# A change to a kernel

A Trainium2 kernel in raw Bass. Each change is traced through the code before it is run; then its result is given, and at the end why.

## The inputs

From the reference program:

~~~python
kernel_name = 'mk_decoder_postln_d1_seqx_r8_32a30b'
~~~

The reference program's inputs, by name, type and shape:

~~~text
x: float32 [16, 64, 256]
ctx_2048: float32 [16, 64, 256]
L0_attn_Wq: float32 [256, 1536]
L0_attn_Wk: float32 [256, 1536]
L0_attn_Wv: float32 [256, 384]
L0_attn_Wb: float32 [256, 12]
L0_attn_Wa: float32 [256, 12]
L0_attn_Wg: float32 [256, 384]
L0_attn_Wo: float32 [384, 256]
L0_attn_conv_wq: float32 [1536, 4]
L0_attn_conv_wk: float32 [1536, 4]
L0_attn_conv_wv: float32 [384, 4]
L0_attn_A_log: float32 [12]
L0_attn_dt_bias: float32 [12]
L0_attn_norm_w: float32 [32]
L0_xattn_ln_w: float32 [256]
L0_xattn_ln_b: float32 [256]
L0_xattn_wq: float32 [2048, 256]
L0_xattn_wq_scale: float32 []
L0_xattn_q_in_scale: float32 [256]
L0_xattn_wqx: float32 [2048, 256]
L0_xattn_wqx_scale: float32 []
L0_xattn_qx_in_scale: float32 [256]
L0_xattn_wk: float32 [1024, 256]
L0_xattn_wk_scale: float32 []
L0_xattn_k_in_scale: float32 [256]
L0_xattn_wv: float32 [1024, 256]
L0_xattn_wv_scale: float32 []
L0_xattn_v_in_scale: float32 [256]
L0_xattn_w_kv_x: float32 [2048, 256]
L0_xattn_qln_w: float32 [128]
L0_xattn_qln_b: float32 [128]
L0_xattn_kln_w: float32 [128]
L0_xattn_kln_b: float32 [128]
L0_xattn_qxln_w: float32 [128]
L0_xattn_qxln_b: float32 [128]
L0_xattn_kxln_w: float32 [128]
L0_xattn_kxln_b: float32 [128]
L0_xattn_wproj: float32 [256, 4096]
L0_xattn_proj_w_scale: float32 []
L0_xattn_proj_in_scale: float32 []
L0_xattn_proj_smooth: float32 [4096]
L0_ffn_gate_w: float32 [8, 256]
L0_ffn_expert_fc1: float32 [8, 176, 256]
L0_ffn_expert_fc2: float32 [8, 176, 256]
L0_ffn_expert_proj: float32 [8, 256, 176]
L0_ffn_shared_fc1: float32 [704, 256]
L0_ffn_shared_fc2: float32 [704, 256]
L0_ffn_shared_proj: float32 [256, 704]
L0_ffn_shared_gate_w: float32 [1, 256]
~~~

## The kernel

This version passes the check below. Parts that the changes do not touch are left out, as marked.

~~~python
from contextlib import ExitStack
from itertools import chain
import numpy as np
import concourse.bass as bass
from concourse import mybir
F32 = mybir.dt.float32
F16 = mybir.dt.float16
BF16 = mybir.dt.bfloat16
U16 = mybir.dt.uint16
U32 = mybir.dt.uint32
ALU = mybir.AluOpType
ACT = mybir.ActivationFunctionType
AX = mybir.AxisListType
P = 128
T = 64
D = 256
KT = D // P
# ... lines 18 to 21 left out
HV = H * DV
NPAIR = H // 2
CH1 = 24 + 2 * H * P + 2 * HV
WS = 64.0
# ... lines 26 to 34 left out
class Tile:
    def __init__(self, off, reg=None, stride=2):
        self.off, self.reg, self.stride = off, reg, stride
# ... lines 38 to 40 left out
    def before(self, n=1):
# ... lines 42 to 48 left out
class Signal:
    def __init__(self, sem, per):
        self.sem, self.per = sem, per
    def wait(self, eng, t, k):
        if t.exists:
            eng.wait_ge(self.sem, t.value(self.per, k))
    def count(self, eng, t, k):
# ... lines 56 to 59 left out
        return eng.snap(reg, min_val=0)
class Chain:
    def __init__(self, eng, sem):
        self.eng, self.sem, self.n = eng, sem, 0
    def __call__(self, ins):
        self.n += 1
        ins.then_inc(self.sem, 1)
        self.eng.wait_ge(self.sem, self.n)
class TileChain:
    def __init__(self, eng, sem):
        self.eng, self.sem, self.per, self.n, self.t = eng, sem, 0, 0, None
# ... lines 71 to 78 left out
    def wait(self, n=None):
        self.eng.wait_ge(self.sem, self.t.value(self.per, self.n if n is None else n))
# ... lines 81 to 101 left out
class WeightCut:
    NSLOT = 4
    def __init__(self, nc, ctx, io):
        def sb(name, shape):
            return ctx.enter_context(nc.sbuf_tensor(name, [P] + shape, F32))
        def sem(name):
            return ctx.enter_context(nc.semaphore(name))
        self.io = io
        chunk = KT * 512
        halves = UN * 4 * chunk // 2
        self.region = sb("region", [self.NSLOT * chunk + 2 * halves])
        at = self.NSLOT * chunk
        self.raw = self.region[:, 0:at].rearrange("p (s k n) -> p s k n", k=KT, n=512)
        self.w2h, self.w2l = (
            self.region[:, at + i * halves:at + (i + 1) * halves].bitcast(F16).rearrange(
                "p (u c k n) -> p u c k n", u=UN, c=4, k=KT) for i in range(2))
        self.wmean = sb("wmean", [self.NSLOT, 8])
        self.prm = sb("prm", [12 + 8 + 6 + 32])
        self.insc = self.prm[:, 4:12]
        self.order = [("w", u, c) for u in range(UN) for c in range(4)] + [("ctx", k, 0) for k in range(2)] + \
                     [("wp", k, 0) for k in range(8)]
        self.prm_loaded = sem("prm_loaded")
        self.loaded = [sem(f"raw_loaded{i}") for i in range(self.NSLOT)]
        self.scaled, self.summed, self.mean_done = sem("w_scaled"), sem("w_summed"), sem("w_mean")
        self.centered, self.high_done, self.low_done = sem("w_centered"), sem("w_hi"), sem("w_lo")
# ... lines 127 to 136 left out
    def count(self, kind, n):
# ... lines 138 to 140 left out
    def wait_loaded(self, eng, n):
        eng.wait_ge(self.loaded[n % self.NSLOT], 16 * (n // self.NSLOT + 1))
    def load(self, sp, n):
        what, a, b = self.order[n]
        if n >= self.NSLOT:
            last = self.order[n - self.NSLOT][0]
            sp.wait_ge(self.high_done if last == "wp" else self.low_done, n - self.NSLOT + 1)
        dst = self.slot(n)
        if what == "w":
            src = self.io["w2"].rearrange("(k p) n -> p k n", p=P)[:, :, a * CH2 + b * 512:a * CH2 + (b + 1) * 512]
        elif what == "ctx":
            src = self.io["ctxT"].rearrange("(k p) n -> p k n", p=P)[:, :, a * 512:(a + 1) * 512]
        else:
            src = self.io["wproj"].rearrange("(n p) c -> p n c", p=P)[:, a * 4:(a + 1) * 4, :]
            dst = dst.rearrange("p k n -> p (k n)").rearrange("p (n c) -> p n c", c=D)
        sp.dma_start(dst, src).then_inc(self.loaded[n % self.NSLOT], 16)
# ... lines 157 to 165 left out
    def mean(self, v, n):
        if not self.is_centered(n):
            return
        if self.is_scaled(n):
            v.wait_ge(self.scaled, self.count(self.is_scaled, n))
# ... lines 171 to 173 left out
        v.tensor_reduce(means, self.slot(n).rearrange("p k (h d) -> p (k h) d", d=P), AX.X, ALU.add).then_inc(self.summed, 1)
        v.wait_ge(self.summed, self.count(self.is_centered, n))
        v.tensor_scalar(means, means, -1.0 / P, None, ALU.mult).then_inc(self.mean_done, 1)
    def center(self, pool, n):
        if self.is_centered(n):
            heads = self.slot(n).rearrange("p k (h d) -> p (k h) d", d=P)
            pool.wait_ge(self.mean_done, self.count(self.is_centered, n))
            pool.tensor_tensor(heads, heads, over(self.wmean[:, n % self.NSLOT], 2, [P, 8, P]), ALU.add).then_inc(self.centered, 1)
    def high(self, act, n, dst):
        src = self.slot(n)
        if self.order[n][0] == "wp":
            src = src.rearrange("p k n -> p (k n)")
        if self.is_scaled(n):
            act.wait_ge(self.scaled, self.count(self.is_scaled, n))
        if self.is_centered(n):
            act.wait_ge(self.centered, self.count(self.is_centered, n))
        act.activation(dst, src, ACT.Copy, scale=self.scale_of(n)).then_inc(self.high_done, 1)
    def low(self, v, n, high, dst):
        v.wait_ge(self.high_done, n + 1)
        v.scalar_tensor_tensor(dst, self.slot(n), self.scale_of(n), high, ALU.mult, ALU.subtract).then_inc(self.low_done, 1)
    def act_step(self, act, n):
        if n + 1 < EARLY:
            self.by_input(act, n + 1)
        _, u, c = self.order[n]
        self.high(act, n, self.w2h[:, u, c])
    def dve_step(self, v, n):
        if n + 1 < EARLY:
            self.mean(v, n + 1)
        _, u, c = self.order[n]
        self.low(v, n, self.w2h[:, u, c], self.w2l[:, u, c])
def stage1(nc, io, X, cut):
    with ExitStack() as ctx:
        def sb(name, shape, dt=F32):
            return ctx.enter_context(nc.sbuf_tensor(name, [P] + shape, dt))
        def pb(name):
            return ctx.enter_context(nc.psum_tensor(name, [P, 512], F32))
        def sem(name):
            return ctx.enter_context(nc.semaphore(name))
        def sig(name, per):
            return Signal(sem(name), per)
        def part(start, words):
            return cut.region[:, start:start + words], start + words
# ... lines 216 to 223 left out
        wo32 = sb("wo32", [3, D])
        woh = sb("woh", [3, D], F16)
        wol = sb("wol", [3, D], F16)
# ... lines 227 to 270 left out
        on = sb("on", [HV])
        onh = sb("onh", [3, P], F16)
        onl = sb("onl", [3, P], F16)
        y = sb("y", [D])
        st = sb("st", [6])
        mv = sb("mv", [2])
        rs = sb("rs", [1])
# ... lines 278 to 294 left out
        pch, ptile, pend = sem("pool_setup"), sem("pool_tile"), sem("pool_end")
        proj_ready = sig("proj_ready", 7)
        gg_ready, gg_done = sig("gg_ready", 1), sig("gg_done", 1)
        tap_done, conv_done, summed, silu_done = sig("tap_done", 7), sig("conv_done", 7), sig("conv_summed", 7), sig("silu_done", 7)
        sq_done = sig("sq_done", 6)
        gram_ready, gram_used, norm_ready = sig("gram_ready", 6), sig("gram_used", 6), sig("norm_ready", 6)
        n2_done, bp_done, rn_done = sig("n2_done", 1), sig("bp_done", 1), sig("rn_done", 1)
        vt_ready, v_done = sig("vt_ready", 1), sig("v_done", 1)
        u_scaled, u_masked = sig("u_scaled", 2), sig("u_masked", 2)
        ud_stored, ue_loaded = sig("ud_stored", 16 * NBLK), sig("ue_loaded", 32)
        y_done, yd_stored, xf_loaded = sig("y_done", 1), sig("yd_stored", 32), sig("xf_loaded", 16 * NBLK)
        sol_ready, sol_used = sig("sol_ready", SOLVE), sig("sol_used", SOLVE - 1)
        sqo_done, ms_done, rr_done = sig("sqo_done", 1), sig("ms_done", 1), sig("rr_done", 1)
        gsn_done, on_done, onT_ready = sig("gsn_done", 1), sig("on_done", 1), sig("onT_ready", 1)
        onh_done, onl_done, wo_ready = sig("onh_done", 1), sig("onl_done", 1), sig("wo_ready", 1)
        res_done, mv_done, rs_done, x1_done = sig("res_done", 1), sig("mv_done", 1), sig("rs_done", 1), sig("x1_done", 1)
        def unit_cols(u):
            return 24 + 512 * u
        GG = 24 + 512 * NPAIR + HV
        with nc.Block() as block:
            @block.sync
            def _(sp):
                sp.dma_start(xT32[:], io["xT"].rearrange("(k p) n -> p k n", p=P)).then_inc(s_x, 16)
                w1 = io["w1"].rearrange("(k p) n -> p k n", p=P)
                for i in range(NW):
                    sp.dma_start(w32[:, :, wcut[i]:wcut[i + 1]], w1[:, :, wcut[i]:wcut[i + 1]]).then_inc(s_w[i], 16)
                    if i == 0:
                        sp.dma_start(consts[:], io["consts"]).then_inc(s_c, 16)
                        for dst, src in ((eyes[:].rearrange("p a b -> p (a b)"), "eyes"), (cw[:], "convw"), (dtb[:], "dtb"),
                                         (alog[:], "alog"), (normw[:], "normw")):
                            sp.dma_start(dst, io[src]).then_inc(s_c, 16)
                sp.dma_start(X[:], io["x"].rearrange("(t p) d -> p t d", p=P)).then_inc(s_X, 16)
                sp.dma_start(wo32[:], io["wo"].rearrange("(k p) n -> p k n", p=P)).then_inc(s_wo, 16)
                sp.dma_start(cut.prm[:], io["prm2"]).then_inc(cut.prm_loaded, 16)
                def back(t, while_eliminated=(), while_stored=()):
# ... lines 330 to 332 left out
                    scaled, ue_read, stored, y_before, y_now, xf_before, yd_now, sol_before = (
                        (s.sem, s.count(sp, n, k)) if n.exists else None for s, n, k in waits)
# ... lines 335 to 347 left out
                    for n in while_eliminated:
                        cut.load(sp, n)
# ... lines 350 to 355 left out
                    for n in while_stored:
                        cut.load(sp, n)
# ... lines 358 to 366 left out
                def front(t, tb, tf):
                    if t is not None and t.reg is None and t.off == NT - 1:
                        sp.wait_ge(s_wh, NW + 1)
                        sp.wait_ge(s_wl, NW + 1)
                        for n in range(cut.NSLOT):
                            cut.load(sp, n)
                    if tb is not None and t is None:
                        back(tb, range(cut.NSLOT, 7), range(7, 8))
                        for n in range(8, EARLY):
                            cut.load(sp, n)
# ... lines 377 to 383 left out
            def _(pe):
# ... lines 385 to 392 left out
                for t in range(NT):
                    tok = slice(t * P, (t + 1) * P)
# ... lines 395 to 459 left out
                def solve(t, k):
                    q = t.parity
                    if k == 1:
                        xf_loaded.wait(pe, t, 16 * NBLK)
                        v_done.wait(pe, t, 1)
                        res_done.wait(pe, t.before(), 1)
# ... lines 466 to 516 left out
            def _(act):
                act.wait_ge(s_x, 16)
                act.activation(xh[:], xT32[:], ACT.Copy).then_inc(s_xh, 1)
                for i in range(NW):
                    act.wait_ge(s_w[i], 16)
                    act.activation(wh[:, :, wcut[i]:wcut[i + 1]], w32[:, :, wcut[i]:wcut[i + 1]], ACT.Copy,
                                   scale=WS).then_inc(s_wh, 1)
# ... lines 524 to 531 left out
                act.activation(woh[:], wo32[:], ACT.Copy, scale=WS).then_inc(s_wh, 1)
# ... lines 533 to 545 left out
                def silu(t, u):
                    summed.wait(act, t, u + 1)
                    if u < 6:
                        (gram_ready.wait(act, t, u - 1) if u >= 2 else gram_ready.wait(act, t.before(), 5 + u))
                        (sq_done.wait(act, t, u - 1) if u >= 2 else sq_done.wait(act, t.before(), 5 + u))
                        act.activation(kq[:, u % 2].rearrange("p a b n -> p (a b n)"),
                                       acc[:, u % 2].rearrange("p c n -> p (c n)"), ACT.Silu,
                                       scale=1 / WS).then_inc(silu_done.sem, 1)
                    else:
                        vt_ready.wait(act, t.before(), 1)
                        act.activation(vT[:], acc[:, u % 2, 0:3, :], ACT.Silu, scale=1 / WS).then_inc(silu_done.sem, 1)
# ... lines 557 to 560 left out
                def gate(t):
                    gg_ready.wait(act, t, 1)
                    on_done.wait(act, t.before(2), 1)
                    act.activation(gs[:, t.parity, :], proj[1][:, 0:HV], ACT.Silu, scale=1 / WS).then_inc(gg_done.sem, 1)
# ... lines 565 to 598 left out
            def _(pool):
# ... lines 600 to 614 left out
                def scale_u(tb):
# ... lines 616 to 618 left out
                    rs_done.wait(pool, tb.before(2), 1)
# ... lines 620 to 645 left out
                def deviation(tf):
                    mv_done.wait(pool, tf, 1)
                    ec(pool.tensor_tensor(rs[:], mv[:, 1:2], epsc[:, 0:1], ALU.add))
                    pool.tensor_tensor(rs[:], rs[:], mhalf[:, 0:1], ALU.pow).then_inc(rs_done.sem, 1)
# ... lines 650 to 699 left out
            def _(v):
                ch = Chain(v, dch)
                v.wait_ge(s_xh, 1)
                v.tensor_tensor(xl[:], xT32[:], xh[:], ALU.subtract).then_inc(s_xl, 1)
                def w_low(i):
                    v.wait_ge(s_wh, i + 1)
                    c = slice(wcut[i], wcut[i + 1])
                    v.scalar_tensor_tensor(wl[:, :, c], w32[:, :, c], WS, wh[:, :, c], ALU.mult,
                                           ALU.subtract).then_inc(s_wl, 1)
# ... lines 709 to 738 left out
                v.scalar_tensor_tensor(wol[:], wo32[:], WS, woh[:], ALU.mult, ALU.subtract).then_inc(s_wl, 1)
# ... lines 740 to 748 left out
                def conv(t, u):
# ... lines 750 to 752 left out
                    for tap in range(1, 3):
                        for c in range(n):
                            if tap > 1:
                                cc.wait(marks[c])
                            src = proj[u % 2][:, c * P:(c + 1) * P].rearrange("p (b t) -> p b t", b=2)[:, :, 0:T - tap]
                            dst = acc[:, u % 2, c, :].rearrange("p (b t) -> p b t", b=2)[:, :, tap:T]
                            i = v.scalar_tensor_tensor(dst, src, cw[:, 4 * u + c, 3 - tap:4 - tap], dst, ALU.mult, ALU.add)
# ... lines 760 to 764 left out
                def gram_use(t, u):
# ... lines 766 to 769 left out
                    for b in range(2):
                        r = slice(b * T, (b + 1) * T)
                        for a in range(2):
                            src = gram[u % 2][r, :].rearrange("p (h a n) -> p h a n", h=2, a=2)[:, :, a, r]
                            i = v.tensor_tensor(UP[r, q, 2 * u:2 * u + 2, a, r], src,
# ... lines 775 to 794 left out
                def eliminate(t, s0, s1):
# ... lines 796 to 800 left out
                    for s in range(s0, s1):
# ... lines 802 to 807 left out
                        i = v.tensor_tensor(Yn[0:2 * YP, 0:n, s + 1:], Yn[0:2 * YP, 0:n, s + 1:], Yt[0:2 * YP, 0:n, 0:m],
                                            ALU.subtract)
# ... lines 810 to 814 left out
                def sol_use(t, k):
                    sol_ready.wait(v, t, k)
                    q = t.parity
                    src, dst = sol[k % 2][:, 0:HV], w[:, (k + 1) % 2]
                    if k == SOLVE - 1:
                        i = v.tensor_tensor(dst.rearrange("p (h d) -> p h d", h=H), src.rearrange("p (h d) -> p h d", h=H),
                                            over(Bp[:, q], 2, [P, H, DV]), ALU.mult)
                    elif k % 2:
                        i = v.tensor_copy(dst, src)
                    else:
                        i = v.tensor_tensor(dst, V[:, q], src, ALU.subtract)
                    i.then_inc(sol_used.sem, 1)
                def end(t, part):
                    q = t.parity
                    xt = X[:, bass.ds(t.value(1), 1), :].rearrange("p a d -> p (a d)")
                    if part == 1:
                        ec.start(t)
                        sqo_done.wait(v, t, 1)
                        v.tensor_reduce(ms[:], sqo[:].rearrange("p (h d) -> p h d", h=H), AX.X, ALU.add).then_inc(ms_done.sem, 1)
# ... lines 834 to 841 left out
                    elif part == 3:
                        onh_done.wait(v, t, 1)
                        wo_ready.wait(v, t.before(), 1)
                        v.tensor_tensor(onl[:].rearrange("p c n -> p (c n)"), turn[:, 0:HV],
                                        onh[:].rearrange("p c n -> p (c n)"), ALU.subtract).then_inc(onl_done.sem, 1)
                    elif part == 4:
                        wo_ready.wait(v, t, 1)
                        v.scalar_tensor_tensor(y[:], sol[1][:, 0:D], 1 / WS, xt, ALU.mult, ALU.add).then_inc(res_done.sem, 1)
                        res_done.wait(v, t, 1)
                        ec(v.bn_stats(st[:], y[:]))
                        v.memset(spare[:], 0.0)
                        v.bn_aggr(mv[:], st[:]).then_inc(mv_done.sem, 1)
                    else:
                        rs_done.wait(v, t, 1)
                        v.tensor_scalar(xt, y[:], mv[:, 0:1], rs[:, 0:1], ALU.subtract, ALU.mult).then_inc(x1_done.sem, 1)
                def ending(tf, part):
                    if tf is not None:
                        end(tf, part)
                        yield
                def cut_steps(t, tb, point):
                    if t is None:
                        if tb is not None and point == 0:
# ... lines 864 to 914 left out
def skewed_units(eng, ahead, unit):
# ... lines 916 to 922 left out
    with eng.Fori(0, NT - 3) as i:
        for u in range(2 * UN, 3 * UN):
            unit(Tile(u - 1, i, UN), Tile(u, i, UN), Tile(u + 1, i, UN), Tile(1, i, 1) if u % UN == 1 else None)
    for n in range(UN * (NT - 1), UN * NT):
        whole(n)
    unit(Tile(UN * NT - 1), None, None, None)
# ... lines 929 to 935 stand in the diff
        def pb(name):
            return ctx.enter_context(nc.psum_tensor(name, [P, 512], F32))
        def sem(name):
            return ctx.enter_context(nc.semaphore(name))
        def sig(name, per):
            return Signal(sem(name), per)
        w2h, w2l = cut.w2h, cut.w2l
        wp = sb("wp", [NH2, D], F16)
# ... lines 944 to 957 left out
        xn = sb("xn", [NT, D])
# ... lines 959 to 962 left out
        mv = sb("mv2", [NT, 2])
        rs = sb("rs2", [NT, 1])
# ... lines 965 to 979 left out
        y = sb("y2", [D])
# ... lines 981 to 987 left out
        dch, pch = sem("dve_setup2"), sem("pool_setup2")
        dun, pun, dti, pti = sem("dve_unit"), sem("pool_unit"), sem("dve_tile2"), sem("pool_tile2")
        dqu = sem("dve_quantise")
        q_ready, v_ready = sig("q_ready", 3), sig("v_ready", 1)
        ms_done, rq_done, qn_done = sig("ms2_done", 3), sig("rq_done", 3), sig("qn_done", 3)
        tq_ready, tq_used, v_used = sig("tq_ready", 3), sig("tq_used", 3), sig("v_used", 1)
        sc_ready, sub_done, exp_done, p_done = sig("sc_ready", 1), sig("sub_done", 1), sig("exp_done", 1), sig("p_done", 1)
        rc_done = sig("rc_done", 1)
        pt_ready, pt_used, pv_ready, y_done, cat_done = (sig("pt_ready", 1), sig("pt_used", 1), sig("pv_ready", 1),
                                                         sig("y2_done", 1), sig("cat_done", 1))
        wp_ready, mv_done, rs_done, x2_done, yt_done = (sig("wp_ready", 1), sig("mv2_done", 1), sig("rs2_done", 1),
                                                        sig("x2_done", 1), sig("yt_done", 1))
        def turned(c):
            return pj[c] if c else tq
        def is_self(u):
            return u < UN // 2
        cuts = {1: cut.chunks("ctx")}
        cuts.update({3 + j: cut.chunks("wp")[4 * j:4 * j + 4] for j in range(2)})
        quants = {n: [n + 1] for n in range(NT - 1)}
# ... lines 1007 to 1011 left out
            return both
        with nc.Block() as block:
            @block.sync
            def _(sp):
# ... lines 1016 to 1021 stand in the diff
                for t in range(NT):
                    pe.wait_ge(s_xn, t + 1)
                    if t >= 2:
                        pe.wait_ge(s_ln, t - 1)
                    for k in range(KT):
# ... lines 1027 to 1059 left out
                def turn(n, c):
# ... lines 1061 to 1064 left out
                    for j in range(4):
                        dst = bank[:, j * P:(j + 1) * P]
                        if c < 2:
                            dst = bank[:, j // 2 * D:(j // 2 + 1) * D].rearrange("p (b h s) -> p h b s", b=2, h=2)[:, j % 2]
                        i = pe.transpose(dst, qn[:, c, j * P:(j + 1) * P], ident[:])
                    i.then_inc(tq_ready.sem, 1)
                def scores(n):
# ... lines 1072 to 1074 left out
                    for g in range(4):
                        for b in range(2):
                            s = slice(b * T, (b + 1) * T)
# ... lines 1078 to 1080 left out
                def turn_p(n, te):
                    p_done.wait(pe, n, 1)
                    pt_used.wait(pe, n.before(), 1)
                    if te is not None:
                        yt_done.wait(pe, te, 1)
# ... lines 1086 to 1088 left out
                def values(n):
# ... lines 1090 to 1092 left out
                    for g in range(4):
                        for b in range(2):
                            r = slice(b * T, (b + 1) * T)
# ... lines 1096 to 1098 left out
                def project(te, l):
                    cat_done.wait(pe, last_unit(te), 1)
                    pt_used.wait(pe, last_unit(te) if l is None else l, 1)
                    if te.reg is None and te.off == 0:
                        pe.wait_ge(cut.high_done, len(cut.order))
                    for h in range(NH2):
                        i = pe.matmul(ptb[:, 0:D], cat[:, h, :], wp[:, h, :], start=h == 0, stop=h == NH2 - 1)
                    i.then_inc(wp_ready.sem, 1)
# ... lines 1107 to 1132 left out
            def _(act):
# ... lines 1134 to 1140 left out
                def step(n):
                    for m in cuts.get(n, []):
                        cut.wait_loaded(act, m)
                        what, a, _ = cut.order[m]
# ... lines 1145 to 1155 left out
                def affine(n, c):
# ... lines 1157 to 1160 left out
                    if c == 2:
                        dst = kT[:, n.parity].rearrange("p g n -> p (g n)")
                    else:
                        dst = qT[:, n.parity, 2 * c:2 * c + 2].rearrange("p g b h s -> p (g b h s)")
# ... lines 1165 to 1195 left out
            def _(pool):
# ... lines 1197 to 1199 left out
                def inv_dev_x(t):
                    pool.wait_ge(s_mv, t + 1)
                    ch(pool.tensor_scalar(rs[:, t], mv[:, t, 1:2], EPS, 1.0, ALU.add, ALU.mult))
                    pool.tensor_tensor(rs[:, t], rs[:, t], mhalf[:, 0:1], ALU.pow).then_inc(s_rs, 1)
# ... lines 1204 to 1229 left out
                def unit(l, n, m, te):
# ... lines 1231 to 1239 left out
                    if te is not None:
                        tc.start(te)
                        mv_done.wait(pool, te, 1)
                        tc(pool.tensor_tensor(rs[:, 0], mv[:, 0, 1:2], spare[:], ALU.add))
                        pool.tensor_tensor(rs[:, 0], rs[:, 0], mhalf[:, 0:1], ALU.pow).then_inc(rs_done.sem, 1)
                skewed_units(pool, ahead, with_setup(step, unit))
            @block.vector
            def _(v):
# ... lines 1248 to 1253 left out
                v.tensor_scalar(rsm[:, 16:], rsm[:, 16:], 1 / WS, None, ALU.mult)
# ... lines 1255 to 1258 left out
                v.memset(epsw[:, 3:4], EPS * WS * WS).then_inc(s_c2, 1)
                def quantise(yv, mg, last):
# ... lines 1261 to 1265 left out
                    v.tensor_tensor(yv, yv, mg, ALU.subtract).then_inc(last["sem"], 1)
# ... lines 1267 to 1269 left out
                def step(n):
                    for m in cuts.get(n, []):
                        what, a, _ = cut.order[m]
                        if what == "ctx":
                            half = slice(a * 512, (a + 1) * 512)
# ... lines 1275 to 1277 left out
                def stats(t):
                    ch(v.bn_stats(st[:, t], X[:, t, :]))
                    v.bn_aggr(mv[:, t], st[:, t]).then_inc(s_mv, 1)
                def normalise(t):
                    v.wait_ge(s_rs, t + 1)
                    v.tensor_scalar(xn[:, t], X[:, t, :], mv[:, t, 0:1], rs[:, t], ALU.subtract, ALU.mult).then_inc(s_xn, 1)
# ... lines 1284 to 1300 left out
                def spread(n):
# ... lines 1302 to 1304 left out
                    uc(v.tensor_reduce(mx[:], s3, AX.X, ALU.max))
                    pt_ready.wait(v, n.before(2), 1)
                    v.tensor_tensor(sc[:, n.parity].rearrange("p (g t) -> p g t", t=T), s3, over(mx[:], 2, [P, 8, T]),
                                    ALU.subtract).then_inc(sub_done.sem, 1)
                def inv_sum(n):
                    exp_done.wait(v, n, 1)
                    uc(v.tensor_reduce(sm[:], sc[:, n.parity].rearrange("p (g t) -> p g t", t=T), AX.X, ALU.add))
                    p_done.wait(v, n.before(), 1)
                    v.reciprocal(rc[:], sm[:]).then_inc(rc_done.sem, 1)
                def quant_values(l):
# ... lines 1315 to 1317 left out
                    if u == 0:
                        wp_ready.wait(v, Tile(l.off // UN - 1, l.reg, 1), 1)
# ... lines 1320 to 1326 left out
                def unit(l, n, m, te):
# ... lines 1328 to 1336 left out
                    if te is not None:
                        tc.start(te)
                        wp_ready.wait(v, te, 1)
                        xt = X[:, bass.ds(te.value(1), 1), :].rearrange("p a d -> p (a d)")
                        v.scalar_tensor_tensor(y[:], ptb[:, 0:D], pscale[:, 0:1], xt, ALU.mult, ALU.add).then_inc(yt_done.sem, 1)
                        yt_done.wait(v, te, 1)
                        tc(v.bn_stats(st[:, 0], y[:]))
                        v.memset(mx[:, 0:1], 0.0)
                        v.bn_aggr(mv[:, 0], st[:, 0]).then_inc(mv_done.sem, 1)
                    if l is not None:
                        quant_values(l)
                    if te is not None:
                        rs_done.wait(v, te, 1)
                        v.tensor_scalar(xt, y[:], mv[:, 0, 0:1], rs[:, 0], ALU.subtract, ALU.mult).then_inc(x2_done.sem, 1)
                skewed_units(v, ahead, with_setup(step, unit))
E = 8
FE = 176
FC = 2 * FE
NC3 = 6
FF = NC3 * FC
NB3 = -(-FF // P)
NG3 = -(-NB3 // 4)
def skewed_tiles(eng, front):
    front(Tile(0), None)
    front(Tile(1), Tile(0))
    front(Tile(2), Tile(1))
    with eng.Fori(0, (NT - 4) // 2) as i:
        front(Tile(3, i), Tile(2, i))
# ... lines 1365 to 1371 stand in the diff
        def pb(name):
            return ctx.enter_context(nc.psum_tensor(name, [P, 512], F32))
        def sem(name):
# ... lines 1375 to 1382 stand in the diff
        wdl = sb("wdl", [NG3 * 4, D], F16)
        wr32 = sb("wr32", [KT, E + 1])
        wrh = sb("wrh", [KT, E + 1], F16)
        wrl = sb("wrl", [KT, E + 1], F16)
# ... lines 1387 to 1399 left out
        s1 = sb("s1", [2, FC])
        h = sb("h3", [2, NB3 * P])
        hTh = sb("hTh", [2, 512], F16)
        hTl = sb("hTl", [2, 512], F16)
        y = sb("y3", [D])
        st = sb("st3", [6])
        mv = sb("mv3", [2])
        rs = sb("rs3", [1])
        epsc = sb("eps3", [1])
        mhalf = sb("mhalf3", [1])
        spare = sb("spare3", [1])
        ob = sb("ob", [2, D])
        h1b = [pb("h1a"), pb("h1b")]
        h2b = [pb("h2a"), pb("h2b")]
# ... lines 1414 to 1422 stand in the diff
        dch, dti, pti, pch = sem("dve_setup3"), sem("dve_tile3"), sem("pool_tile3"), sem("pool_setup3")
        up_ready, silu_done, h_done = sig("up_ready", NC3), sig("silu3_done", NC3), sig("h_done", NC3)
        t_ready, hi_done, lo_done, down_done = (sig("t_ready", NG3), sig("hi3_done", NG3), sig("lo3_done", NG3),
# ... lines 1426 to 1433 stand in the diff
        with nc.Block() as block:
            @block.sync
            def _(sp):
# ... lines 1437 to 1455 stand in the diff
                    row = t.value(P) if t.reg is None else sp.snap(t.value(P))
                    sp.wait_ge(out_ready.sem, ready)
                    if before.exists:
                        sp.wait_ge(stored.sem, landed)
                    sp.dma_start(out[bass.ds(row, P), :], ob[:, t.parity]).then_inc(stored.sem, 16)
# ... lines 1461 to 1466 left out
            def _(pe):
                pe.wait_ge(s_id, 32)
                for t in range(NT):
                    if t >= 2:
                        pe.wait_ge(s_xl, t - 1)
                    for k in range(KT):
                        i = pe.transpose(tb_[t % 2][:, k * P:(k + 1) * P], X[:, t, k * P:(k + 1) * P], ident[:])
                    i.then_inc(s_xT, 1)
                pe.wait_ge(s_xl, NT)
                pe.wait_ge(s_wrl, 1)
                for t in range(NT):
                    tok = slice(t * P, (t + 1) * P)
# ... lines 1479 to 1483 left out
                def up(t, c):
                    two_before(pe, h_done, t, c, NC3)
                    if t.reg is None and t.off == 0:
                        pe.wait_ge(s_lo, c + 1)
                    tok = bass.ds(t.value(P), P)
                    for bank, w0 in ((h1b[c % 2], 0), (h2b[c % 2], FC)):
                        for k in range(KT):
                            for j, (a, b) in enumerate(((xh, wuh), (xh, wul), (xl, wuh))):
                                i = pe.matmul(bank[:, 0:FC], a[:, k, tok], b[:, c, k, w0:w0 + FC],
                                              start=k == 0 and j == 0, stop=k == KT - 1 and j == 2)
                    i.then_inc(up_ready.sem, 1)
                def turn(t, g):
                    h_done.wait(pe, t, NC3)
                    two_before(pe, lo_done, t, g, NG3)
                    for j in range(min(4, NB3 - 4 * g)):
                        b = 4 * g + j
                        i = pe.transpose(tb_[(t.parity + g) % 2][:, j * P:(j + 1) * P], h[:, t.parity, b * P:(b + 1) * P],
                                         ident[:])
                    i.then_inc(t_ready.sem, 1)
                def down(t, g):
                    lo_done.wait(pe, t, g + 1)
# ... lines 1505 to 1511 stand in the diff
                    for j in range(m):
                        b = 4 * g + j
                        c = slice(j * P, (j + 1) * P)
                        for x, (a, w) in enumerate(((hTh, wdh), (hTh, wdl), (hTl, wdh))):
                            i = pe.matmul(yb[t.parity][:, 0:D], a[:, q, c], w[:, b, :], start=b == 0 and x == 0,
                                          stop=b == NB3 - 1 and x == 2)
                    i.then_inc(down_done.sem, 1)
                def front(t, tb):
                    for c in range(NC3):
                        if t is not None:
                            up(t, c)
                        if tb is not None:
                            if c < NG3:
                                turn(tb, c)
                            if c > 0:
                                down(tb, c - 1)
                skewed_tiles(pe, front)
            @block.scalar
            def _(act):
# ... lines 1531 to 1555 stand in the diff
                    two_before(act, h_done, t, c, NC3)
                    act.activation(s1[:, c % 2], h1b[c % 2][:, 0:FC], ACT.Silu, scale=1 / WS).then_inc(silu_done.sem, 1)
                def high(t, g):
                    t_ready.wait(act, t, g + 1)
                    two_before(act, down_done, t, g, NG3)
                    q, n = (t.parity + g) % 2, min(4, NB3 - 4 * g) * P
                    act.activation(hTh[:, q, 0:n], tb_[q][:, 0:n], ACT.Copy).then_inc(hi_done.sem, 1)
                def front(t, tb):
                    for c in range(NC3):
                        if t is not None:
                            silu(t, c)
                        if tb is not None and c < NG3:
                            high(tb, c)
                skewed_tiles(act, front)
            @block.gpsimd
            def _(pool):
                pool.memset(epsc[:], EPS)
# ... lines 1573 to 1578 stand in the diff
                        pc.start(tb)
                        mv_done.wait(pool, tb, 1)
                        pc(pool.tensor_tensor(rs[:], mv[:, 1:2], epsc[:], ALU.add))
                        pool.tensor_tensor(rs[:], rs[:], mhalf[:], ALU.pow).then_inc(rs_done.sem, 1)
                skewed_tiles(pool, front)
            @block.vector
            def _(v):
                ch = Chain(v, dch)
                v.wait_ge(s_wrh, 1)
# ... lines 1588 to 1615 stand in the diff
                ch(v.tensor_tensor(pr[:], pr[:], over(m2[:, :, 1], 2, [P, NT, E]), ALU.mult))
                for t in range(NT):
                    i = v.max(top[:, t], pr[:, t])
                ch(i)
# ... lines 1620 to 1625 left out
                ch(v.tensor_tensor(m2[:], over(iota[:], 1, [P, NT, E]), idf[:, :, 1:2].broadcast_to([P, NT, E]), ALU.is_equal))
                ch(v.tensor_tensor(m1[:], m1[:], m2[:], ALU.add))
                v.scalar_tensor_tensor(gate[:, :, 0:E], pr[:], 1 / WS, m1[:], ALU.mult, ALU.mult)
                v.wait_ge(s_ze, 1)
# ... lines 1630 to 1637 stand in the diff
                def gated(t, c):
                    silu_done.wait(v, t, c + 1)
                    if c == 0:
                        t_ready.wait(v, t.before(2), NG3)
                    gt = gate[:, bass.ds(t.value(1), 1), :].rearrange("p a e -> p (a e)")
                    for j in range(2 if c < E // 2 else 1):
                        e, n = (2 * c + j, FE) if c < E // 2 else (E, FC)
                        i = v.scalar_tensor_tensor(h[:, t.parity, c * FC + j * FE:c * FC + j * FE + n],
# ... lines 1646 to 1648 left out
                def low(t, g):
                    hi_done.wait(v, t, g + 1)
                    two_before(v, down_done, t, g, NG3)
                    q, n = (t.parity + g) % 2, min(4, NB3 - 4 * g) * P
                    v.tensor_tensor(hTl[:, q, 0:n], tb_[q][:, 0:n], hTh[:, q, 0:n], ALU.subtract).then_inc(lo_done.sem, 1)
                def finish(t):
                    down_done.wait(v, t, NG3)
                    vc.start(t)
                    xt = X[:, bass.ds(t.value(1), 1), :].rearrange("p a d -> p (a d)")
                    v.scalar_tensor_tensor(y[:], yb[t.parity][:, 0:D], 1 / WS, xt, ALU.mult, ALU.add).then_inc(yt_done.sem, 1)
                    yt_done.wait(v, t, 1)
                    vc(v.bn_stats(st[:], y[:]))
                    v.memset(spare[:], 0.0)
                    v.bn_aggr(mv[:], st[:]).then_inc(mv_done.sem, 1)
                    rs_done.wait(v, t, 1)
                    stored.wait(v, t.before(2), 16)
                    v.tensor_scalar(ob[:, t.parity], y[:], mv[:, 0:1], rs[:, 0:1], ALU.subtract,
                                    ALU.mult).then_inc(out_ready.sem, 1)
                def front(t, tb):
                    for c in range(NC3):
                        if t is not None:
                            gated(t, c)
                        if tb is not None and c < NG3:
                            low(tb, c)
                    if tb is not None:
                        finish(tb)
                skewed_tiles(v, front)
def program(nc, io, outs):
# ... lines 1677 to 1685 stand in the diff
    A = {k: np.asarray(v) for k, v in inputs.items()}
    L = lambda n: A["L0_attn_" + n]
    rows = lambda a: np.ascontiguousarray(np.broadcast_to(a.reshape(1, -1), (P, a.size)))
    cuts = lambda a: [a[:, h * P:(h + 1) * P] for h in range(H)]
# ... lines 1690 to 1703 left out
    x = A["x"].reshape(NTOK, D)
# ... lines 1705 to 1725 left out
    arrays.update({"w2": np.concatenate(w2, axis=1), "wproj": Y("wproj").T, "ctxT": A["ctx_2048"].reshape(NTOK, D).T,
                   "prm2": np.concatenate(prm2, axis=1)})
    Z = lambda n: A["L0_ffn_" + n]
    e1, e2 = Z("expert_fc1").reshape(E * FE, D).T, Z("expert_fc2").reshape(E * FE, D).T
    f1, f2 = np.concatenate([e1, Z("shared_fc1").T], axis=1), np.concatenate([e2, Z("shared_fc2").T], axis=1)
    wu = [w[:, c * FC:(c + 1) * FC] for c in range(NC3) for w in (f1, f2)]
    wd = np.concatenate([Z("expert_proj").transpose(0, 2, 1).reshape(E * FE, D), Z("shared_proj").T,
                         np.zeros((NB3 * P - FF, D), np.float32)])
    arrays.update({"wu": np.concatenate(wu, axis=1), "wd": wd,
# ... lines 1735 to 1737 left out
    feed, io = {}, {}
    for n, a in arrays.items():
        a = np.ascontiguousarray(a)
        feed["in_" + n] = a
        io[n] = nc.dram_tensor("in_" + n, a.shape, F32, kind="ExternalInput").ap()
    out = nc.dram_tensor("out_0", (NTOK, D), F32, kind="ExternalOutput").ap()
    program(nc, io, [out])
    r = run(nc, [feed], core_ids=[0])
    return r.results[0]["out_0"].reshape(16, T, D)
~~~

## The check

Each version is built for the chip and then run in the instruction-level simulator with its race detector on. The run must end, and the outputs must be finite and agree with the reference within bounds. A version can fail by a data race, a semaphore race, a deadlock, NaN or inf, wrong values, a read of memory that it has not written, or a refusal by the build. The simulator fills memory that was never written with NaN and refuses most reads of bytes that still belong to an earlier tile.

## Change 1, to the kernel above

~~~diff
--- before.py
+++ after.py
@@ -929,7 +929,7 @@
     unit(None, None, None, Tile(NT - 1))
 def last_unit(t):
     return Tile(t.off * UN + UN - 1, t.reg, UN)
-def stage2(nc, io, X, cut):
+def stage2(nc, io, X, cut, ew):
     with ExitStack() as ctx:
         def sb(name, shape, dt=F32):
             return ctx.enter_context(nc.sbuf_tensor(name, [P] + shape, dt))
@@ -1016,6 +1016,9 @@
                 sp.dma_start(ident[:], io["consts"][:, 0:P]).then_inc(s_id, 16)
                 for n in range(EARLY, len(cut.order)):
                     cut.load(sp, n)
+                sp.wait_ge(cut.high_done, len(cut.order))
+                for n in range(ew.first):
+                    ew.load(sp, n)
             @block.tensor
             def _(pe):
                 pe.wait_ge(s_id, 16)
@@ -1365,7 +1368,25 @@
         front(Tile(4, i), Tile(3, i))
     front(Tile(NT - 1), Tile(NT - 2))
     front(None, Tile(NT - 1))
-def stage3(nc, io, X, out):
+class ExpertWeights:
+    def __init__(self, nc, ctx, io, cut):
+        self.io = io
+        self.size = 4 * FC
+        self.count = NC3 + NG3
+        self.first = cut.NSLOT * KT * 512 // self.size
+        self.raw = cut.region[:, 0:self.count * self.size].rearrange("p (n c) -> p n c", c=self.size)
+        self.loaded = [ctx.enter_context(nc.semaphore(f"expert_w_loaded{n}")) for n in range(self.count)]
+    def load(self, sp, n):
+        if n < NC3:
+            src = self.io["wu"].rearrange("(k p) n -> p k n", p=P)[:, :, n * 2 * FC:(n + 1) * 2 * FC]
+            dst = self.raw[:, n].rearrange("p (k n) -> p k n", k=KT)
+        else:
+            b = 4 * (n - NC3)
+            m = min(4, NB3 - b)
+            src = self.io["wd"].rearrange("(n p) c -> p n c", p=P)[:, b:b + m, :]
+            dst = self.raw[:, n, 0:m * D].rearrange("p (n c) -> p n c", c=D)
+        sp.dma_start(dst, src).then_inc(self.loaded[n], 16)
+def stage3(nc, io, X, ew, out):
     with ExitStack() as ctx:
         def sb(name, shape, dt=F32):
             return ctx.enter_context(nc.sbuf_tensor(name, [P] + shape, dt))
@@ -1375,8 +1396,7 @@
             return ctx.enter_context(nc.semaphore(name))
         def sig(name, per):
             return Signal(sem(name), per)
-        NSLOT = 4
-        raw = sb("raw3", [NSLOT, 2 * 2 * FC])
+        raw = ew.raw
         wuh = sb("wuh", [NC3, KT, 2 * FC], F16)
         wul = sb("wul", [NC3, KT, 2 * FC], F16)
         wdh = sb("wdh", [NG3 * 4, D], F16)
@@ -1414,9 +1434,8 @@
         tb_ = [pb("tA"), pb("tB")]
         yb = [pb("yA"), pb("yB")]
         s_id, s_wr = sem("ident3_loaded"), sem("wr_loaded")
-        NU = NC3 + NG3
-        s_raw = [sem(f"raw3_loaded{i}") for i in range(NSLOT)]
-        s_hi, s_lo, s_wrh, s_wrl = sem("w3_hi"), sem("w3_lo"), sem("wr_hi"), sem("wr_lo")
+        NU = ew.count
+        s_hi, s_lo, s_dlo, s_wrh, s_wrl = sem("w3_hi"), sem("w3_up_lo"), sem("w3_down_lo"), sem("wr_hi"), sem("wr_lo")
         s_xT, s_xh, s_xl, s_lg = sem("x3T"), sem("x3_hi"), sem("x3_lo"), sem("logits")
         s_mx, s_e, s_z, s_ze, s_gate, s_zero = (sem("soft_in"), sem("soft_exp"), sem("gate_in"), sem("gate_exp"),
                                                 sem("gates_done"), sem("zero3"))
@@ -1426,8 +1445,6 @@
                                                 sig("down_done", NG3))
         yt_done, mv_done, rs_done, out_ready, stored = (sig("y3_done", 1), sig("mv3_done", 1), sig("rs3_done", 1),
                                                         sig("out_ready", 1), sig("out_stored", 16))
-        def raw_here(eng, n):
-            eng.wait_ge(s_raw[n % NSLOT], 16 * (n // NSLOT + 1))
         def two_before(eng, s, t, k, per):
             if t.reg is not None or t.off * per + k - 1 > 0:
                 eng.wait_ge(s.sem, t.value(per, k - 1))
@@ -1437,19 +1454,8 @@
                 sp.dma_start(ident[:], io["consts"][:, 0:P]).then_inc(s_id, 16)
                 sp.dma_start(iota[:], io["iota"]).then_inc(s_id, 16)
                 sp.dma_start(wr32[:], io["wr"].rearrange("(k p) n -> p k n", p=P)).then_inc(s_wr, 16)
-                wu = io["wu"].rearrange("(k p) n -> p k n", p=P)
-                wd = io["wd"].rearrange("(n p) c -> p n c", p=P)
-                for n in range(NU):
-                    if n >= NSLOT:
-                        sp.wait_ge(s_lo, n - NSLOT + 1)
-                    if n < NC3:
-                        sp.dma_start(raw[:, n % NSLOT, 0:4 * FC].rearrange("p (k n) -> p k n", k=KT),
-                                     wu[:, :, n * 2 * FC:(n + 1) * 2 * FC]).then_inc(s_raw[n % NSLOT], 16)
-                    else:
-                        b = 4 * (n - NC3)
-                        m = min(4, NB3 - b)
-                        sp.dma_start(raw[:, n % NSLOT, 0:m * D].rearrange("p (n c) -> p n c", c=D),
-                                     wd[:, b:b + m, :]).then_inc(s_raw[n % NSLOT], 16)
+                for n in range(ew.first, NU):
+                    ew.load(sp, n)
                 def store(t):
                     ready, before = out_ready.count(sp, t, 1), t.before()
                     landed = stored.count(sp, before, 16) if before.exists else None
@@ -1505,7 +1511,7 @@
                     if g == 0:
                         yt_done.wait(pe, t.before(2), 1)
                         if t.reg is None and t.off == 0:
-                            pe.wait_ge(s_lo, NU)
+                            pe.wait_ge(s_dlo, NG3)
                             pe.wait_ge(s_gate, 1)
                     q = (t.parity + g) % 2
                     m = min(4, NB3 - 4 * g)
@@ -1531,25 +1537,27 @@
                 act.wait_ge(s_wr, 16)
                 act.activation(wrh[:], wr32[:], ACT.Copy, scale=WS).then_inc(s_wrh, 1)
                 def cut(n):
-                    raw_here(act, n)
+                    act.wait_ge(ew.loaded[n], 16)
                     if n < NC3:
-                        dst, src = wuh[:, n].rearrange("p k n -> p (k n)"), raw[:, n % NSLOT, 0:4 * FC]
+                        dst, src = wuh[:, n].rearrange("p k n -> p (k n)"), raw[:, n]
                     else:
                         b = 4 * (n - NC3)
                         m = min(4, NB3 - b)
-                        dst, src = wdh[:, b:b + m].rearrange("p n c -> p (n c)"), raw[:, n % NSLOT, 0:m * D]
+                        dst, src = wdh[:, b:b + m].rearrange("p n c -> p (n c)"), raw[:, n, 0:m * D]
                     act.activation(dst, src, ACT.Copy, scale=WS).then_inc(s_hi, 1)
                 for t in range(NT):
                     act.wait_ge(s_xT, t + 1)
                     act.activation(xh[:, :, t * P:(t + 1) * P], tb_[t % 2][:, 0:D].rearrange("p (k n) -> p k n", k=KT),
                                    ACT.Copy).then_inc(s_xh, 1)
-                    if t < 4:
+                    if t < 3:
                         cut(t)
+                for n in range(3, NC3):
+                    cut(n)
                 act.wait_ge(s_mx, 1)
                 act.activation(pr[:], pr[:], ACT.Exp).then_inc(s_e, 1)
                 act.wait_ge(s_z, 1)
                 act.activation(mx[:], lg[:, :, E], ACT.Exp, scale=-1.0).then_inc(s_ze, 1)
-                for n in range(4, NU):
+                for n in range(NC3, NU):
                     cut(n)
                 def silu(t, c):
                     up_ready.wait(act, t, c + 1)
@@ -1573,6 +1581,12 @@
                 pool.memset(mhalf[:], -0.5).then_inc(pch, 1)
                 pool.memset(h[:, :, FF:], 0.0).then_inc(s_zero, 1)
                 pool.wait_ge(pch, 1)
+                for g in range(NG3):
+                    b = 4 * g
+                    m = min(4, NB3 - b)
+                    pool.wait_ge(s_hi, NC3 + g + 1)
+                    hi, lo = (w[:, b:b + m].rearrange("p n c -> p (n c)") for w in (wdh, wdl))
+                    pool.scalar_tensor_tensor(lo, raw[:, NC3 + g, 0:m * D], WS, hi, ALU.mult, ALU.subtract).then_inc(s_dlo, 1)
                 pc = TileChain(pool, pti)
                 def front(t, tb):
                     if tb is not None:
@@ -1588,28 +1602,24 @@
                 v.scalar_tensor_tensor(wrl[:], wr32[:], WS, wrh[:], ALU.mult, ALU.subtract).then_inc(s_wrl, 1)
                 def cut(n):
                     v.wait_ge(s_hi, n + 1)
-                    if n < NC3:
-                        c = slice(0, 4 * FC)
-                        hi, lo = (w[:, n].rearrange("p k n -> p (k n)") for w in (wuh, wul))
-                    else:
-                        b = 4 * (n - NC3)
-                        m = min(4, NB3 - b)
-                        c = slice(0, m * D)
-                        hi, lo = (w[:, b:b + m].rearrange("p n c -> p (n c)") for w in (wdh, wdl))
-                    v.scalar_tensor_tensor(lo, raw[:, n % NSLOT, c], WS, hi, ALU.mult, ALU.subtract).then_inc(s_lo, 1)
+                    hi, lo = (w[:, n].rearrange("p k n -> p (k n)") for w in (wuh, wul))
+                    v.scalar_tensor_tensor(lo, raw[:, n], WS, hi, ALU.mult, ALU.subtract).then_inc(s_lo, 1)
                 for t in range(NT):
                     v.wait_ge(s_xh, t + 1)
                     tok = slice(t * P, (t + 1) * P)
                     v.tensor_tensor(xl[:, :, tok], tb_[t % 2][:, 0:D].rearrange("p (k n) -> p k n", k=KT), xh[:, :, tok],
                                     ALU.subtract).then_inc(s_xl, 1)
-                    if t < 4:
+                    if t < 3:
                         cut(t)
+                cut(3)
                 v.wait_ge(s_lg, 1)
                 v.tensor_scalar(lg[:].rearrange("p t e -> p (t e)"), yb[0][:, 0:NT * (E + 1)], 1 / WS, None,
                                 ALU.mult).then_inc(s_z, 1)
                 v.wait_ge(s_z, 1)
                 ch(v.tensor_reduce(m1[:, :, 0], lg[:, :, 0:E], AX.X, ALU.max))
                 v.tensor_tensor(pr[:], lg[:, :, 0:E], over(m1[:, :, 0], 2, [P, NT, E]), ALU.subtract).then_inc(s_mx, 1)
+                for n in range(4, NC3):
+                    cut(n)
                 v.wait_ge(s_e, 1)
                 ch(v.tensor_reduce(m2[:, :, 0], pr[:], AX.X, ALU.add))
                 ch(v.reciprocal(m2[:, :, 1], m2[:, :, 0]))
@@ -1630,8 +1640,6 @@
                 ch(v.tensor_scalar(mx[:], mx[:], 1.0, None, ALU.add))
                 ch(v.reciprocal(mx[:], mx[:]))
                 v.tensor_scalar(gate[:, :, E], mx[:], 1 / WS, None, ALU.mult).then_inc(s_gate, 1)
-                for n in range(4, NU):
-                    cut(n)
                 v.wait_ge(s_gate, 1)
                 v.wait_ge(s_zero, 1)
                 vc = TileChain(v, dti)
@@ -1677,9 +1685,10 @@
     with ExitStack() as ctx:
         X = ctx.enter_context(nc.sbuf_tensor("X", [P, NT, D], F32))
         cut = WeightCut(nc, ctx, io)
+        ew = ExpertWeights(nc, ctx, io, cut)
         stage1(nc, io, X, cut)
-        stage2(nc, io, X, cut)
-        stage3(nc, io, X, outs[0])
+        stage2(nc, io, X, cut, ew)
+        stage3(nc, io, X, ew, outs[0])
 def kernel(**inputs):
     import concourse.bacc as bacc
     from concourse.bass_utils import run_bass_kernel_spmd as run
~~~

### Trace

1. Inventory, in diff order.
   - stage2 takes `ew`. Its SP block gains `sp.wait_ge(cut.high_done, len(cut.order))` and loads `ew` for n in `range(ew.first)`.
   - A new class `ExpertWeights` views `cut.region` and owns 11 `expert_w_loaded` semaphores.
   - stage3 drops `raw3` and `s_raw`, takes `raw = ew.raw`, adds `s_dlo`, and loses `raw_here`.
   - SP in stage3 loads the rest with no slot wait.
   - PE `down` waits on `s_dlo` instead of `s_lo`.
   - ACT runs cuts 3..5 after its tile loop, ahead of `s_mx` (4 and 5 stood behind it before), and does 6..10 afterwards.
   - Pool cuts the low parts of `wdl`.
   - DVE keeps cuts 0..5, with 4 and 5 placed after `s_mx`.
   - `program` builds `ew` before stage1.

2. Does the view fit in the region? FC = 352, FF = 6*352 = 2112, NB3 = 17 and NG3 = 5. So `size` = 1408 and `count` = 11, which is 15488 words. The region holds `NSLOT * chunk + 2 * halves` = 4096 + 4096*UN words. The UN line is left out. The eight "wp" chunks each carry four 128-row blocks into `wp` of shape `[NH2, D]`, so NH2 = 32. A unit handles 8 heads (4 groups of 2), which gives UN = 4 and a region of 20480 words. 15488 fits. SBUF use falls in stage3 by 4*1408*4 = 22528 bytes per partition, and nothing grows elsewhere.

3. Which words do the early loads hit? `first` = 4096 // 1408 = 2. Unit 0 covers words 0..1407 and unit 1 covers 1408..2815. The stage2 slots are 1024 words each, so slots 0, 1 and the first part of slot 2 are overwritten. `w2h` starts at 4096 and is untouched while stage2's matmuls still read it.

4. Are all readers of slots 0..2 finished? `order` has 16 + 2 + 8 = 26 entries. The last occupants are n=24 (slot 0), n=25 (slot 1) and n=22 (slot 2), all "wp", read by ACT's `high` alone. `high_done` reaches 26 only after n=25, and the increments ride on ACT's own instructions. Could a DVE `low` of an earlier occupant linger? "ctx" n=16 and 17 were in slots 0 and 1. SP waited for `low_done` >= 17 and 18 before loading 20 and 21, and for `low_done` >= 15 before loading 18 into slot 2. The same SP queue then issues the new loads, so these readers are ordered too.

5. Can that SP wait hang? All 26 loads are issued before it, and nothing later in stage2's SP block feeds another engine within stage2. PE already waits for the same value in `project`. The wait is reachable.

6. The loads may still be in flight when stage2's block ends. Their semaphores come from `program`'s ExitStack, so they stay live through stage3. Each receives one DMA, +16, and ACT does `act.wait_ge(ew.loaded[n], 16)`. The Trainium skill's DMA page says that only the full 16 means all data landed, and warns about two DMAs sharing one semaphore. Here each unit has its own, so a partial count cannot satisfy the wait.

7. Stage3 SP issues n=2..10 immediately: words 2816..15487, over slots 2 and 3, all of `w2h` (4096..12287) and part of `w2l`. The readers are stage2's matmuls and the cut steps. The edge is the end of stage2's Block, the same edge that lets stage3's tensors and PSUM banks take over stage2's space. No stage3 SP load writes a unit twice, so removing `sp.wait_ge(s_lo, n - NSLOT + 1)` leaves no reuse uncovered.

8. Shapes. `raw[:, n]` is [P, 1408]. `wuh[:, n]` flattened is KT*2*FC = 1408. The down units take m*D = 1024 words for g=0..3 and 256 for g=4 (b=16, m=1), and both load and readers use `0:m * D`. The unwritten tails of these units are never read.

9. ACT and DVE counting. ACT cuts 0, 1, 2 with tiles, 3, 4, 5 after tile 7, then 6..10, so `s_hi` = n+1 still names unit n. DVE waits 1..3 inside the tile loop, 4 for `cut(3)`, then 5 and 6. Is there a cycle? DVE at `cut(3)` needs `s_hi` 4, which ACT reaches before waiting on `s_mx`. `s_mx` needs `s_lg`, and PE produces that from all the `s_xl` and `s_wrl` increments, before `up`. Then ACT runs Exp while DVE runs cuts 4 and 5, whose `s_hi` 6 preceded ACT's `s_mx` wait. DVE then takes `s_e`. No loop forms.

10. PE waits. `up(0, c)` needs `s_lo` c+1, at most 6, and DVE supplies six. `down` needs `s_dlo` 5, and Pool supplies five. Each Pool step waits on `s_hi` 7..11, so reaching 5 also implies that `wdh` is complete. `s_gate` still guards `yb[0]` against DVE's logit read.

11. Pool. `pool.wait_ge(s_hi, NC3 + g + 1)` orders both the read of `wdh` and that of `raw`: ACT waited for the load before the increment. Outputs lie in distinct blocks of `wdl` in SBUF, and no operand is PSUM. Is `scalar_tensor_tensor` legal there? The Trainium skill does not say so for this opcode on GpSimd. It gives Pool elementwise two-input work and forbids only PSUM. The operands are fp32, an immediate and fp16 in SBUF. This remains the one unproved operand.

12. Can Pool's new loop starve anyone? `s_zero` is incremented before it, so DVE's wait for the `h` tail passes. `rs_done` comes later and needs `s_hi` 11, which ACT reaches before its first `silu`, depending only on loads, `s_xT`, `s_mx` and `s_z`. No cycle.

13. On DVE, the removed cuts stood between the increment and the wait of `s_gate`, and carried no other wait that a later reader needed. Cuts 4 and 5 touch only `raw`, `wuh` and `wul`, while ACT rewrites `pr`.

14. Weighing: the riskiest new access is the early write of region words 0..2815 during stage2, closed by `sp.wait_ge(cut.high_done, len(cut.order))` together with SP's earlier `low_done` waits. Counts, shapes and wait order all close. A small doubt remains about the Pool instruction at the build. The forecast is that the version passes.

Verdict before the run: it passes the check (chance of passing: 82 in 100).

### Result

The version was refused by the build.

~~~text
ValueError: I-11022: Engine Pool is invalid for TensorScalarPtr instruction. Must be DVE. A scalar_tensor_tensor runs only on the Vector engine (DVE), and the compiler refuses the program. Use nc.vector.scalar_tensor_tensor
  line 1753, in kernel: program(nc, io, [out])
  line 1691, in program: stage3(nc, io, X, ew, outs[0])
  line 1578, in stage3: @block.gpsimd
  line 1589, in _: pool.scalar_tensor_tensor(lo, raw[:, NC3 + g, 0:m * D], WS, hi, ALU.mult, ALU.subtract).then_inc(s_dlo, 1)
~~~

## Trying a fix

Step 11 left open whether `scalar_tensor_tensor` is legal on GpSimd. I-11022 settles it at line 1589, the new `s_dlo` loop: only DVE takes it. The repair must keep the down cuts on Pool with legal instructions: scale `raw` in place, wait on `pch`, then subtract `hi`.

~~~diff
--- before.py
+++ after.py
@@ -1587,5 +1587,8 @@
                     pool.wait_ge(s_hi, NC3 + g + 1)
                     hi, lo = (w[:, b:b + m].rearrange("p n c -> p (n c)") for w in (wdh, wdl))
-                    pool.scalar_tensor_tensor(lo, raw[:, NC3 + g, 0:m * D], WS, hi, ALU.mult, ALU.subtract).then_inc(s_dlo, 1)
+                    src = raw[:, NC3 + g, 0:m * D]
+                    pool.tensor_scalar(src, src, WS, None, ALU.mult).then_inc(pch, 1)
+                    pool.wait_ge(pch, g + 2)
+                    pool.tensor_tensor(lo, src, hi, ALU.subtract).then_inc(s_dlo, 1)
                 pc = TileChain(pool, pti)
                 def front(t, tb):
~~~

The kernel already builds `tensor_scalar` and `tensor_tensor` on Pool. The in-place write follows ACT's read, because `s_hi` reaches NC3 + g + 1 only after it, and no DVE cut reads these units. `pch` stands at 1 before the loop, so g + 2 counts each scaling, and WS = 64.0 scales exactly. The risks are the mixed fp32 and fp16 operands on Pool and a fault in the early loads that the build hid. Neither outweighs the ordering traced. Chance of passing: 86 in 100.

The patched version stopped with an error in the simulator.

~~~text
RuntimeError: Attempt to wait on semaphore #185 out_ready but uncleared and last updated by onh_done
~~~

### A second try, on top of the first

The first fault is gone and one it hid now shows: the version builds. The message says that semaphore #185, waited on as `out_ready`, still holds increments of stage1's `onh_done`. The change adds 11 `expert_w_loaded` and `s_dlo` and drops four `s_raw`: eight more live by stage3. Likely the allocator hands out unused semaphores first, then released ones. Stage1 releases in reverse, `onh_done` seventh, so eight fewer puts `out_ready` back on an unused one. Stage3's SP has no wait before its store, so it would meet that first; `stored`, `rs_done` and others likely share the fault. The repair must save eight. Three load semaphores do: units 0..1, 2..5 and 6..10. Each wait asks for its group's whole count, so no partial count passes.

~~~diff
--- before.py
+++ after.py
@@ -1376,5 +1376,11 @@
         self.first = cut.NSLOT * KT * 512 // self.size
         self.raw = cut.region[:, 0:self.count * self.size].rearrange("p (n c) -> p n c", c=self.size)
-        self.loaded = [ctx.enter_context(nc.semaphore(f"expert_w_loaded{n}")) for n in range(self.count)]
+        self.ends = [0, self.first, NC3, self.count]
+        self.loaded = [ctx.enter_context(nc.semaphore(f"expert_w_loaded{n}")) for n in range(3)]
+    def group(self, n):
+        return int(n >= self.first) + int(n >= NC3)
+    def wait_loaded(self, eng, n):
+        g = self.group(n)
+        eng.wait_ge(self.loaded[g], 16 * (self.ends[g + 1] - self.ends[g]))
     def load(self, sp, n):
         if n < NC3:
@@ -1386,5 +1392,5 @@
             src = self.io["wd"].rearrange("(n p) c -> p n c", p=P)[:, b:b + m, :]
             dst = self.raw[:, n, 0:m * D].rearrange("p (n c) -> p n c", c=D)
-        sp.dma_start(dst, src).then_inc(self.loaded[n], 16)
+        sp.dma_start(dst, src).then_inc(self.loaded[self.group(n)], 16)
 def stage3(nc, io, X, ew, out):
     with ExitStack() as ctx:
@@ -1538,5 +1544,5 @@
                 act.activation(wrh[:], wr32[:], ACT.Copy, scale=WS).then_inc(s_wrh, 1)
                 def cut(n):
-                    act.wait_ge(ew.loaded[n], 16)
+                    ew.wait_loaded(act, n)
                     if n < NC3:
                         dst, src = wuh[:, n].rearrange("p k n -> p (k n)"), raw[:, n]
~~~

Three load semaphores and `s_dlo` less the four `s_raw` make a net of zero, so stage3's last semaphores stand where they stood in the passing kernel. The waits ask for 32, 64 and 80, the full sums of 2, 4 and 5 loads, which SP issues without waiting on ACT's cuts in stage3. The risk is a different reuse rule in the allocator, or a later fault in Pool's mixed subtraction that the simulator has not judged. Chance of passing: 85 in 100.

The patched version passed the check.

The run confirms that the Pool pair gives values within bounds and that the regrouping, which saves eight semaphores, clears the second stop; the patched version was not run on a chip. The patch keeps the total down and clears no leftover count, so a later change that adds semaphores may meet the same stop again. That the allocator hands out unused semaphores first was a guess at code not shown. The patch cures both faults for the check. It gives up per-unit waits: `cut(2)` now waits for units 2 to 5, `cut(6)` for 6 to 10.

## Why change 1 failed

Two rules decide the case. The first is the build's own: a `scalar_tensor_tensor` is accepted on the Vector engine alone. Before the change the same instruction stood in DVE's `cut(n)`, and the engine alone made it legal. The scaling in place is safe for the values, since 64.0 is a power of two and the product adds no rounding for ordinary values.

The second rule is the simulator's: a semaphore that an earlier stage incremented, and that nobody cleared, may not be waited on under a new name. Where nothing clears them, semaphores thus act as a budget for the whole program, summed over the stages, even though each stage's ExitStack gives its own back. No printed line clears one. In the kernel before the change the total evidently kept `out_ready` off a used semaphore, and the net rise of eight removed that protection. The order in which numbers are handed out again is inferred; the pass after the count returned to its old value agrees with it.

On a chip. The build refuses this version, so no program exists and nothing reaches a chip.

The trace in hindsight. Step 11 reached the right line and let it through: "It gives Pool elementwise two-input work and forbids only PSUM." That carries a permission for `tensor_tensor` over to a fused instruction with a scalar and two tensors. Step 14 then shrank it to "a small doubt", at 82 for passing.

The printed code offered a warning, though no proof. Every printed `scalar_tensor_tensor` before the change is issued on `v`. The printed Pool arithmetic uses `tensor_tensor` and `tensor_scalar`, even where two operations follow each other, as in `deviation`.

The second fault lay in the inventory. Step 1 listed the 11 new semaphores, the lost `s_raw` and the added `s_dlo`, but no step took the net. Step 2 totalled SBUF words and had no counterpart for semaphores. Step 6 praised one semaphore per unit without counting their cost, and step 14 held that counts close. Whether eight more would be too many could not be told from the printed lines, so this called for a lower chance, not a certain verdict.

The counts of steps 2, 3, 4, 9 and 10 hold: 11 units of 1408 words make 15488, `first` is 2, the order has 26 entries, and the `s_hi`, `s_lo` and `s_dlo` totals are 11, 6 and 5. The patched version keeps these orders and passes.

To carry over. When a change moves an instruction from the Vector engine to Pool, check that the opcode itself is accepted there, apart from its operands: `scalar_tensor_tensor` is refused on Pool, while the patched version builds `tensor_scalar` and `tensor_tensor` there. When a change adds semaphores, total them over the whole program, or see that released ones are cleared before reuse, since a later stage may be handed one that an earlier stage left uncleared.
